# A change to a kernel

A Trainium2 kernel in raw Bass. Each change is traced through the code before it is run; then its result is given, and at the end why.

## The inputs

The reference program's inputs, by name, type and shape:

~~~text
L0_attn_encodings: float32 [1, 4096, 256]
L0_attn_attn_W: float32 [256, 768]
L0_attn_attn_b: float32 [768]
L0_attn_out_W: float32 [256, 256]
L0_attn_out_b: float32 [256]
L0_ffn_gate_w: float32 [256, 64]
L0_ffn_shared_gate_w: float32 [256, 1]
L0_ffn_shared_gate_up_w: float32 [256, 1024]
L0_ffn_shared_down_w: float32 [512, 256]
L0_ffn_expert_gate_up_w: float32 [64, 256, 256]
L0_ffn_expert_down_w: float32 [64, 128, 256]
L0_c: float32 [1, 256]
L0_wmod: float32 [256, 1536]
L1_attn_W_qkv: float32 [16, 256, 48]
L1_attn_W_out: float32 [16, 16, 256]
L1_ffn_gate_w: float32 [12, 256]
L1_ffn_expert_bias: float32 [12]
L1_ffn_w1: float32 [8, 512, 256]
L1_ffn_w2: float32 [8, 256, 512]
L1_c: float32 [1, 256]
L1_wmod: float32 [256, 1536]
~~~

## The kernel

This version passes the check below. Parts that the changes do not touch are left out, as marked.

~~~python
import concourse.bass as bass
import numpy as np
from concourse import mybir
from contextlib import ExitStack
F32 = mybir.dt.float32
BF16 = mybir.dt.bfloat16
I32 = mybir.dt.int32
U32 = mybir.dt.uint32
ALU = mybir.AluOpType
ACT = mybir.ActivationFunctionType
AX = mybir.AxisListType
P = 128
T = 4096
D = 256
KD = D // P
NT = T // P
CH = 512
NC = T // CH
TPC = CH // P
H = 16
HS = D // H
# ... lines 22 to 29 stand in the diff
LOOK = 12
SLOTS = 2 * QUADS
RING = 3
E0, I0, CAP, TOPK = 64, 128, 128, 8
IS = 512
ROW0 = D + E0
E1, EZ, F1 = 8, 4, 512
ET = E1 + EZ
class Env:
    pass
def new_sem(nc, e, name):
    e.sems.append(e.layer.enter_context(nc.semaphore(name)))
    return e.sems[-1]
def recycle_semaphores(nc, e):
    with nc.Block() as block:
        @block.sync
        def _(sp):
            for s in e.sems:
                sp.sem_clear(s)
    e.layer.close()
    e.sems = []
def settle(eng):
# ... lines 52 to 54 left out
def setup(nc, e, a):
    with ExitStack() as ctx:
        def sb(name, shape, dt=F32):
            return ctx.enter_context(nc.sbuf_tensor(name, shape, dt))
# ... lines 59 to 68 left out
        rows = ctx.enter_context(nc.psum_tensor("rows", [P, 10, D], F32))
# ... lines 70 to 75 left out
        with nc.Block() as block:
            @block.sync
            def _(sp):
                for l, c in enumerate((a.L0_c, a.L1_c)):
# ... lines 80 to 88 left out
                for l, w in enumerate((a.L0_wmod, a.L1_wmod)):
                    sp.dma_start(wmod[:, l, :, :], w.rearrange("(k p) n -> p k n", p=P)).then_inc(wmod_loaded, 16)
                xv = a.x.rearrange("(c t p) d -> c p t d", t=TPC, p=P)
                for c in range(NC):
                    sp.dma_start(e.X[:, c * TPC:(c + 1) * TPC, :], xv[c]).then_inc(x_loaded, 16)
                sp.wait_ge(x_loaded, 16 * NC)
            @block.gpsimd
            def _(pool):
                nc.gpsimd.memset(e.ident[:, :], 0.0).then_inc(pool_step, 1)
                nc.gpsimd.memset(e.mask_k[:, :], 0.0).then_inc(pool_step, 1)
# ... lines 99 to 105 left out
                nc.gpsimd.affine_select(out=e.mask_k[:, :], in_=e.mask_k[:, :], compare_op=ALU.is_ge, fill=MASKED,
# ... lines 107 to 115 left out
                nc.gpsimd.tensor_copy(e.ident_b[:, :], e.ident[:, :]).then_inc(const_made, 1)
# ... lines 117 to 121 left out
            def _(dve):
# ... lines 123 to 133 left out
                nc.vector.tensor_scalar(e.bias_qk[:, 0:KD], e.bias_qk[:, 0:KD], HS ** -0.5, None, ALU.mult)
# ... lines 135 to 139 left out
                nc.vector.tensor_copy(e.row_sb0[:, :], rows[:, 2, :])
                nc.vector.tensor_scalar(e.row_cb0[:, :], rows[:, 3, :], 1.0, None, ALU.add)
                nc.vector.tensor_copy(e.row_sb1[:, :], rows[:, 6, :])
                nc.vector.tensor_scalar(e.row_cb1[:, :], rows[:, 7, :], 1.0, None, ALU.add)
                for src, dst in ((0, e.row_ga0), (1, e.row_gb0), (4, e.row_ga1), (5, e.row_gb1)):
                    link(nc.vector.tensor_scalar(guard[:, 1, :], rows[:, src, :], 0.0, 2.0, ALU.is_ge, ALU.mult))
                    link(nc.vector.tensor_scalar(guard[:, 1, :], guard[:, 1, :], 1.0, None, ALU.subtract))
                    link(nc.vector.tensor_tensor(guard[:, 0, :], guard[:, 1, :], rows[:, src, :], ALU.mult))
                    link(nc.vector.tensor_scalar(guard[:, 0, :], guard[:, 0, :], 0.25, None, ALU.max))
                    link(nc.vector.tensor_tensor(dst[:, :], guard[:, 0, :], guard[:, 1, :], ALU.mult))
                link(nc.vector.tensor_tensor(e.row_ga1[:, :], e.row_ga1[:, :], rows[:, 8, :], ALU.mult))
# ... lines 151 to 154 left out
            def _(pe):
# ... lines 156 to 165 left out
                for j, (l, w) in enumerate(((0, 2), (0, 5), (0, 3), (0, 4), (1, 2), (1, 5), (1, 3), (1, 4))):
                    for k in range(KD):
                        nc.tensor.matmul(rows[:, j, :], c_rep[:, l, k, :], wmod[:, l, k, w * D:(w + 1) * D],
                                         start=(k == 0), stop=(k == KD - 1))
                for k in range(KD):
                    last = nc.tensor.matmul(rows[:, 8, :], e.ones[:, :], w_out1[:, k, :], start=(k == 0), stop=(k == KD - 1))
# ... lines 172 to 195 left out
def project(nc, e, l, w_qkv, bias_v):
    with ExitStack() as ctx:
        def sb(name, shape, dt=F32):
            return ctx.enter_context(nc.sbuf_tensor(f"{name}{l}", shape, dt))
        def ps(name, shape):
            return ctx.enter_context(nc.psum_tensor(f"{name}{l}", shape, F32))
# ... lines 202 to 210 left out
        tp = ps("tp", [P, KD, CH])
        qk = ps("qk", [P, 2, CH])
        vp = ps("vp", [P, 2, TPC // 2, D])
# ... lines 214 to 221 left out
        with nc.Block() as block:
            @block.sync
            def _(sp):
                sp.dma_start(w[:, :, :, :], w_qkv.rearrange("(k p) s n -> p s k n", p=P)).then_inc(w_loaded, 16)
                if bias_v is not None:
                    sp.dma_start(bv[:, :], bias_v.to_broadcast([P, D])).then_inc(w_loaded, 16)
                def body(i):
                    for u in range(2):
                        for m in range(M):
# ... lines 231 to 235 left out
                            sp.dma_start(dst[:, g * P:(g + 1) * P, bass.ds(i * 2 * CH + u * CH, CH)].rearrange("s r t -> r s t"),
# ... lines 237 to 242 left out
            def _(dve):
                if bias_v is None:
                    nc.vector.memset(bv[:, :], 0.0).then_inc(step, 1)
                    dve.wait_ge(step, 1)
                norm_stats(nc, e, dve, l, sem("norm_step"), stats_ready, root_done, lambda t: e.X[:, t, :])
                if bias_v is not None:
                    dve.wait_ge(w_loaded, 32)
                def normalise(i, u):
                    for t in range(TPC):
                        tile = i * 2 * TPC + u * TPC + t
                        nc.vector.tensor_scalar(xn[:, u, t, :], flat(e.X[:, bass.ds(tile, 1), :]),
                                                e.mv[:, bass.ds(tile, 1), 0], e.rstd[:, bass.ds(tile, 1)],
                                                ALU.subtract, ALU.mult).then_inc(xn_ready, 1)
# ... lines 256 to 258 left out
                with dve.Fori(0, NC // 2, 1) as i:
                    for u in range(2):
                        normalise(i, u)
                        for m in range(M):
                            rests(i, u, m)
                        for q in range(TPC // 2):
                            dve.wait_ge(v_ready, i * 2 * 2 + u * 2 + q + 1)
                            for r in range(2):
                                tile = i * 2 * TPC + u * TPC + q * 2 + r
                                nc.vector.tensor_tensor(
                                    e.V[:, :, bass.ds(tile, 1), :].rearrange("p h o c -> p h (o c)"),
# ... lines 270 to 272 left out
            def _(act):
                act.wait_ge(stats_ready, 1)
                nc.scalar.activation(e.root[:, :], e.var[:, :], ACT.Sqrt).then_inc(root_done, 1)
                with act.Fori(0, NC // 2, 1) as i:
                    for u in range(2):
# ... lines 278 to 281 left out
                        for m in range(M):
                            n = i * 2 * M + u * M + m
                            act.wait_ge(qk_ready, n + 1)
                            scale = HS ** -0.5 if m < KD else 1.0
# ... lines 286 to 304 left out
            def _(pe):
                pe.wait_ge(w_loaded, 16 if bias_v is None else 32)
# ... lines 307 to 325 left out
                            pe.wait_ge(v_taken, i * 2 * TPC + u * TPC)
                            for r in range(2):
                                t = q * 2 + r
                                for k in range(KD):
                                    last = nc.tensor.matmul(vp[:, q, r, :], hT[:, u, k, t * P:(t + 1) * P], w[:, 2, k, :],
                                                            start=(k == 0), stop=(k == KD - 1))
                            last.then_inc(v_ready, 1)
def chunk_plan():
    plan = []
    for h in range(2):
        for j in reversed(range(NC)):
            for u in range(j + 1):
                plan.append((h, j, u, u == 0, u == j))
    return plan
def attention(nc, e, l):
    plan = chunk_plan()
    with ExitStack() as ctx:
        def sb(name, shape, dt=F32):
            return ctx.enter_context(nc.sbuf_tensor(f"{name}_a{l}", shape, dt))
        def ps(name, shape):
            return ctx.enter_context(nc.psum_tensor(f"{name}_a{l}", shape, F32))
        def sem(name):
# ... lines 348 to 353 stand in the diff
        block_max = sb("block_max", [P, 2, TPC, NC])
        neg_max = sb("neg_max", [P, TPC])
# ... lines 356 to 363 stand in the diff
        out_ps = aux[:, CH // 2:CH // 2 + TPC * VC].rearrange("p (t c) -> p t c", t=TPC)
        loaded = [sem("loaded0"), sem("loaded1")]
        ones_set, v_staged = sem("ones_set"), sem("v_staged")
        scores_ready, exp_done, pv_done, acc_saved = sem("scores_ready"), sem("exp_done"), sem("pv_done"), sem("acc_saved")
        top_ready, top_taken = sem("top_ready"), sem("top_taken")
# ... lines 369 to 375 stand in the diff
            return (n // SLOTS) * CHUNKS + sum(1 for x in plan[:n % SLOTS] if x[4])
# ... lines 377 to 383 stand in the diff
                def load(p, head):
                    for n, (a, b) in enumerate(PAIRS):
                        sp.dma_start(q_stack[p][n * HS:(n + 1) * HS, :], e.q_heads[a, bass.ds(head, 1), :, :].rearrange("o r t -> (o r) t")
# ... lines 387 to 399 stand in the diff
            def _(pool):
                for p in range(2):
                    nc.gpsimd.memset(k_stack[p][SR:P, :], 1.0).then_inc(ones_set, 1)
                pool.wait_ge(ones_set, 2)
                nc.gpsimd.memset(v_head[:, :, :, HS:VC], 0.0).then_inc(ones_set, 1)
                pool.wait_ge(ones_set, 3)
                nc.gpsimd.memset(v_head[:, :, :, HS:HS + 1], 1.0).then_inc(ones_set, 1)
                def stage(p, head):
                    nc.gpsimd.tensor_copy(v_head[:, p, :, 0:HS], e.V[:, bass.ds(head, 1), :, :].rearrange("p o t c -> p (o t) c")
                                          ).then_inc(v_staged, 1)
                pool.wait_ge(ones_set, 4)
                stage(0, 0)
                stage(1, 1)
                with pool.Fori(0, ITERS - 1, 1) as i:
                    for p in range(2):
                        pool.wait_ge(pv_done, i * SLOTS + HEAD2 * (p + 1))
# ... lines 416 to 452 stand in the diff
                    if c:
                        pe.wait_ge(neg_rows_set, i * CHUNKS + c)
                    if outs is not None:
                        pe.wait_ge(out_taken, i * CHUNKS + outs)
                    for t in range(TPC):
                        last_mm = nc.tensor.transpose(neg_ps[SR:SR + PARTS, t * P:(t + 1) * P], neg_part[:, t, :], e.ident_b[:, :])
                    last_mm.then_inc(neg_rows_ready, 1)
                def outputs(i, c, rows):
                    pe.wait_ge(acc_saved, i * CHUNKS + c + 1)
                    pe.wait_ge(out_taken, i * CHUNKS + c)
                    pe.wait_ge(neg_rows_set, i * CHUNKS + rows)
                    for t in range(TPC):
                        last_mm = nc.tensor.matmul(out_ps[:, t, :], acc_sb[:, t * P:(t + 1) * P], e.sum4[:, :], start=True, stop=True)
# ... lines 466 to 472 stand in the diff
                            pe.wait_ge(v_staged, i * 2 + h + 1)
                    for kb in range(TPC):
                        c0 = P * kb if u == j and j else 0
                        last_mm = nc.tensor.matmul(acc[VC * kb:VC * (kb + 1), c0:CH], v_head[:, h, u * TPC + kb, :],
                                                   prob[:, n % RING, kb, c0:CH], start=first, stop=last, skip_group_check=True)
                    last_mm.then_inc(pv_done, 1)
# ... lines 479 to 504 stand in the diff
                def neg_rows_out(i, c):
# ... lines 506 to 517 stand in the diff
                        act.wait_ge(out_ready, i * CHUNKS + chunks_before(n))
                    nc.scalar.activation(acc_sb[:, :], acc[:, :], ACT.Copy).then_inc(acc_saved, 1)
                for n in range(LOOK - 2):
                    if plan[n][4]:
                        neg_rows_out(0, chunks_before(n))
                with act.Fori(0, ITERS, 1) as i:
# ... lines 524 to 531 stand in the diff
                            save(i, n - 1)
                    save(i, SLOTS - 1)
# ... lines 534 to 545 stand in the diff
                    if s == 0:
                        dve.wait_ge(top_taken, i * TPC * SLOTS + TPC * (n + 1))
                        if c:
                            dve.wait_ge(neg_rows_ready, i * CHUNKS + c)
                        nc.vector.tensor_reduce(neg_part[:, :, 0], block_max[:, j % 2, :, 0:j + 1], AX.X, ALU.max, negate=True)
                        nc.vector.tensor_reduce(neg_max[:, :], block_max[:, j % 2, :, 0:j + 1], AX.X, ALU.max, negate=True).then_inc(step, 1)
                    elif s == 1:
                        dve.wait_ge(step, seen + 1)
                        nc.vector.tensor_tensor(neg_rest[:, :], neg_max[:, :], neg_part[:, :, 0], ALU.subtract).then_inc(step, 1)
                    elif s == 2:
                        dve.wait_ge(step, seen + 2)
                        nc.vector.tensor_copy(neg_part[:, :, 1], neg_rest[:, :]).then_inc(step, 1)
                    else:
                        dve.wait_ge(step, seen + 3)
                        nc.vector.tensor_tensor(neg_part[:, :, 2], neg_rest[:, :], neg_part[:, :, 1], ALU.subtract).then_inc(neg_ready, 1)
                def normalise(i, c, s):
                    h, j = chunk_of(c)
                    if s == 0:
                        dve.wait_ge(out_ready, i * CHUNKS + c + 1)
                        nc.vector.reciprocal(recip[:, :], out_ps[:, :, HS]).then_inc(recip_done, 1)
                    else:
                        dve.wait_ge(recip_done, i * CHUNKS + c + 1)
                        nc.vector.tensor_tensor(e.O[:, j * TPC:(j + 1) * TPC, bass.ds((i * 2 + h) * HS, HS)],
# ... lines 569 to 580 stand in the diff
                    for n in range(SLOTS):
                        tops_down(i, n + LOOK, chunks_before(n - 2) if n > 1 and plan[n - 2][4] else None)
                    for c in (CHUNKS - 2, CHUNKS - 1):
                        normalise(i, c, 0)
                        normalise(i, c, 1)
def project_out(nc, e):
    with ExitStack() as ctx:
        def sem(name):
            return new_sem(nc, e, f"po_{name}")
        o_in = ctx.enter_context(nc.sbuf_tensor("o_in", [P, 2, TPC, D], F32))
        oT = ctx.enter_context(nc.sbuf_tensor("oT", [P, 2, KD, CH], F32))
        tp = ctx.enter_context(nc.psum_tensor("po_tp", [P, KD, CH], F32))
        y = ctx.enter_context(nc.psum_tensor("po_y", [P, 2, TPC, D], F32))
        staged, turned, oT_ready, y_ready, added = sem("staged"), sem("turned"), sem("oT"), sem("y"), sem("added")
        with nc.Block() as block:
            @block.gpsimd
            def _(pool):
                with pool.Fori(0, NC // 2, 1) as i:
                    for u in range(2):
                        pool.wait_ge(turned, i * 2)
                        nc.gpsimd.tensor_copy(o_in[:, u, :, :], e.O[:, bass.ds(i * 2 * TPC + u * TPC, TPC), :]).then_inc(staged, 1)
            @block.tensor
# ... lines 603 to 626 left out
            def _(dve):
                with dve.Fori(0, NC // 2, 1) as i:
                    for u in range(2):
                        dve.wait_ge(y_ready, i * 2 + u + 1)
                        x = e.X[:, bass.ds(i * 2 * TPC + u * TPC, TPC), :]
                        nc.vector.tensor_tensor(x, y[:, u, :, :], x, ALU.add).then_inc(added, 1)
def feed_norm(nc, e, l, gate_w, gate_bias, outs):
    with ExitStack() as ctx:
        def sb(name, shape, dt=F32):
            return ctx.enter_context(nc.sbuf_tensor(f"fn{l}_{name}", shape, dt))
        def ps(name, shape):
            return ctx.enter_context(nc.psum_tensor(f"fn{l}_{name}", shape, F32))
# ... lines 639 to 646 left out
        tp = ps("tp", [P, KD, CH])
        lg = ps("lg", [P, TPC, 128])
        turned_sel = ps("turned_sel", [P, CH])
# ... lines 650 to 656 left out
        xn_ready, turned, hT_ready, rows_ready, lg_ready, lg_taken = sem("xn"), sem("turned"), sem("hT"), sem("rows"), sem("lg"), sem("lg_taken")
# ... lines 658 to 661 left out
        NL = 1 if gate_bias is None else 2
        with nc.Block() as block:
            @block.sync
            def _(sp):
                sp.dma_start(gw[:, :, :], gate_w.rearrange("(k p) n -> p k n", p=P)).then_inc(ld, 16)
                if gate_bias is not None:
                    sp.dma_start(gb[:, :], gate_bias).then_inc(ld, 16)
                if l == 0:
                    table = e.table.rearrange("(c t p) w -> c p t w", t=TPC, p=P)
                    with sp.Fori(0, NC // 2, 1) as i:
                        for u in range(2):
                            sp.wait_ge(rows_ready, i * 2 + u + 1)
                            sp.dma_start(table[bass.ds(i * 2 + u, 1), :, :, 0:D].rearrange("o p t w -> (o p) t w"), row_h[:, u, :, :]).then_inc(stored, 16)
                    sp.wait_ge(stored, 16 * NC)
            @block.vector
            def _(dve):
                norm_stats(nc, e, dve, l, sem("norm_step"), stats_ready, root_done, lambda t: e.X[:, t, :])
# ... lines 679 to 683 left out
                with dve.Fori(0, NC // 2, 1) as i:
                    for u in range(2):
                        dve.wait_ge(rows_ready, i * 2)
                        dve.wait_ge(turned, i * 2)
                        for t in range(TPC):
                            tile = i * 2 * TPC + u * TPC + t
                            nc.vector.tensor_scalar(xn[:, u, t, :], flat(e.X[:, bass.ds(tile, 1), :]), e.mv[:, bass.ds(tile, 1), 0],
                                                    e.rstd[:, bass.ds(tile, 1)], ALU.subtract, ALU.mult).then_inc(xn_ready, 1)
                        dve.wait_ge(lg_ready, i * 2 + u + 1)
                        logits = e.logits[:, bass.ds(i * 2 * TPC + u * TPC, TPC), :]
                        nc.vector.tensor_copy(logits, lg[:, :, 0:G]).then_inc(lg_taken, 1)
                        if l == 0:
# ... lines 696 to 703 left out
                            nc.vector.tensor_tensor(e.chosen[:, bass.ds(i * 2 * TPC + u * TPC, TPC), :], lg[:, :, 0:E0], left[:, :, :], ALU.not_equal).then_inc(scaled, 1)
                            dve.wait_ge(scaled, i * 2 + u + 1)
                            dve.wait_ge(sel_turned, i * 2)
                            nc.vector.tensor_tensor(sel[:, u, :, :], e.chosen[:, bass.ds(i * 2 * TPC + u * TPC, TPC), :],
                                                    rank[:, bass.ds(i * 2 * TPC + u * TPC, TPC)].rearrange("p (t o) -> p t o", o=1).to_broadcast([P, TPC, E0]),
                                                    ALU.mult).then_inc(sel_ready, 1)
            @block.gpsimd
            def _(pool):
                if l == 0:
                    nc.gpsimd.iota(rank_i[:, :], [[-P, NT]], base=T, channel_multiplier=-1).then_inc(rank_ready, 1)
                with pool.Fori(0, NC // 2, 1) as i:
                    for u in range(2):
# ... lines 716 to 719 left out
                        else:
                            dst = e.H[:, bass.ds(i * 2 * TPC + u * TPC, TPC), :]
# ... lines 722 to 727 left out
            def _(act):
                act.wait_ge(stats_ready, 1)
                nc.scalar.activation(e.root[:, :], e.var[:, :], ACT.Sqrt).then_inc(root_done, 1)
                with act.Fori(0, NC // 2, 1) as i:
                    for u in range(2):
                        act.wait_ge(turned, i * 2 + u + 1)
                        act.wait_ge(lg_ready, i * 2)
                        for k in range(KD):
                            nc.scalar.activation(hTc[:, u, k, :], tp[:, k, :], ACT.Identity,
                                                 bias=e.col[:, sb_ + k:sb_ + k + 1], scale=e.col[:, cb + k:cb + k + 1]).then_inc(hT_ready, 1)
                            nc.scalar.activation(e.hT[:, k, bass.ds(i * 2 * CH + u * CH, CH)], tp[:, k, :], ACT.Identity,
                                                 bias=e.col[:, sb_ + k:sb_ + k + 1], scale=e.col[:, cb + k:cb + k + 1]).then_inc(hT_ready, 1)
                        if l == 0:
                            act.wait_ge(sel_turned, i * 2 + u + 1)
                            nc.scalar.activation(e.order[E0 * u:E0 * (u + 1), bass.ds(i * CH, CH)], turned_sel[E0 * u:E0 * (u + 1), :], ACT.Copy).then_inc(order_ready, 1)
            @block.tensor
            def _(pe):
                pe.wait_ge(ld, 16 * NL)
                with pe.Fori(0, NC // 2, 1) as i:
                    for u in range(2):
# ... lines 748 to 757 left out
                        for t in range(TPC):
                            for k in range(KD):
                                last = nc.tensor.matmul(lg[:, t, 0:G], hTc[:, u, k, t * P:(t + 1) * P], gw[:, k, :],
                                                        start=(k == 0), stop=(k == KD - 1 and gate_bias is None))
                            if gate_bias is not None:
# ... lines 763 to 771 left out
def shared_expert(nc, e, a):
    with ExitStack() as ctx:
        def sb(name, shape, dt=F32):
            return ctx.enter_context(nc.sbuf_tensor(f"se_{name}", shape, dt))
        def ps(name, shape):
            return ctx.enter_context(nc.psum_tensor(f"se_{name}", shape, F32))
# ... lines 778 to 790 left out
        first = sb("first", [E0, CAP])
        slot_f = sb("slot_f", [P, 2, E0])
        shared_y = sb("shared_y", [P, 2, TPC, D])
        up = ps("up", [P, 2, 2, CH])
        y = ps("y", [P, TPC, D])
        tk = ps("tk", [P, E0])
# ... lines 797 to 800 left out
        with nc.Block() as block:
            @block.sync
            def _(sp):
# ... lines 804 to 808 left out
                with sp.Fori(0, NC, 1) as i:
                    sp.wait_ge(x_ready, i + 1)
                    sp.dma_start(xs[bass.ds(i, 1)].rearrange("o p t d -> (o p) t d"), e.X[:, bass.ds(i * TPC, TPC), :]).then_inc(stored, 16)
# ... lines 812 to 817 left out
            def _(dve):
# ... lines 819 to 825 left out
                link(nc.vector.tensor_reduce(small[:, 0, :], experts, AX.X, ALU.max))
# ... lines 827 to 829 left out
                link(nc.vector.tensor_reduce(small[:, 1, :], weight[:, :, :], AX.X, ALU.add))
# ... lines 831 to 835 left out
                with dve.Fori(0, NC // 2, 1) as i:
                    for u in range(2):
                        for f in range(FT):
# ... lines 839 to 841 left out
                            if f % 2 == 0:
# ... lines 843 to 850 left out
                                nc.vector.tensor_copy(cand[:, bass.ds(i * 2 * rounds * 8 + r * 8, 8)], eight[:, r, :]).then_inc(found, 1)
                        dve.wait_ge(y_ready, i * 2 + u + 1)
                        for t in range(TPC):
                            tile = i * 2 * TPC + u * TPC + t
                            nc.vector.scalar_tensor_tensor(shared_y[:, u, t, :], y[:, t, :], sig[:, bass.ds(tile, 1)], e.row_gb0[:, :],
                                                           ALU.mult, ALU.mult).then_inc(y_taken, 1)
                        x = e.X[:, bass.ds(i * 2 * TPC + u * TPC, TPC), :]
# ... lines 858 to 860 left out
                for r in range(CAP // 8):
                    link(nc.vector.max(first[:, r * 8:(r + 1) * 8], both[:, :, :]))
                    link(nc.vector.match_replace(both[:, :, :], first[:, r * 8:(r + 1) * 8], both[:, :, :], 0.0))
                dve.wait_ge(tk_ready, 1)
                link(nc.vector.tensor_scalar(slot_f[:, 0, :], tk[:, :], -1.0, float(T), ALU.mult, ALU.add))
                link(nc.vector.tensor_scalar(slot_f[:, 1, :], slot_f[:, 0, :], float(T - 1), None, ALU.min))
# ... lines 867 to 869 left out
            def _(act):
                act.wait_ge(softmax_in, 1)
                nc.scalar.activation(weight[:, :, :], weight[:, :, :], ACT.Exp).then_inc(softmax_ex, 1)
# ... lines 873 to 881 left out
            def _(pe):
                pe.wait_ge(ld, 32)
                with pe.Fori(0, NC // 2, 1) as i:
                    for u in range(2):
                        for f in range(FT):
                            m = u * FT + f
                            pe.wait_ge(a_ready, i * 2 * FT + max(m - 1, 0))
                            for s in range(2):
                                for k in range(KD):
                                    last = nc.tensor.matmul(up[:, m % 2, s, :], wu[:, k, s * IS + f * P:s * IS + (f + 1) * P],
                                                            e.hT[:, k, bass.ds(i * 2 * CH + u * CH, CH)], start=(k == 0), stop=(k == KD - 1))
# ... lines 893 to 900 left out
                nc.tensor.transpose(tk[:, :], first[:, :], e.ident[0:E0, 0:E0]).then_inc(tk_ready, 1)
def routed_experts(nc, e, a):
    R = 4
    with ExitStack() as ctx:
        def sb(name, shape, dt=F32):
            return ctx.enter_context(nc.sbuf_tensor(f"re_{name}", shape, dt))
        def ps(name, shape):
            return ctx.enter_context(nc.psum_tensor(f"re_{name}", shape, F32))
# ... lines 909 to 912 left out
        rows = sb("rows", [P, R, ROW0])
# ... lines 914 to 920 left out
        tp = ps("tp", [P, 2, KD, CAP])
        up = ps("up", [P, 2, 2 * I0])
        ta = ps("ta", [P, 2, CAP])
        y = ps("y", [P, 2, D])
# ... lines 925 to 929 left out
        with nc.Block() as block:
            @block.sync
            def _(sp):
                with sp.Fori(0, E0 // R, 1) as i:
                    for r in range(R):
                        sp.wait_ge(y_ready, i * R)
                        sp.dma_start(wu[:, r, :, :], a.L0_up[bass.ds(i * R + r, 1)].rearrange("o (k p) n -> p (o k) n", p=P)).then_inc(w_loaded[r], 16)
                        sp.dma_start(wd[:, r, :], a.L0_down[bass.ds(i * R + r, 1)].rearrange("o p n -> (o p) n")).then_inc(w_loaded[r], 16)
            @block.gpsimd
            def _(pool):
                with pool.Fori(0, E0 // R, 1) as i:
                    for r in range(R):
                        nc.gpsimd.tensor_copy(at[:, r, 0:1], e.from_token[:, bass.ds(i * R + r, 1)]).then_inc(at_ready, 1)
                        pool.wait_ge(at_ready, i * 2 * R + 2 * r + 1)
                        nc.gpsimd.tensor_copy(at[:, r, 1:2], e.to_token[:, bass.ds(i * R + r, 1)]).then_inc(at_ready, 1)
                        pool.wait_ge(at_ready, i * 2 * R + 2 * r + 2)
                        settle(pool)
                        pool.indirect_dma_start(out=rows[:, r, :], out_offset=None, in_=e.table,
                                                in_offset=bass.IndirectOffsetOnAxis(ap=at[:, r, 0:1], axis=0)).then_inc(gathered[r], 16)
                    for r in range(R):
# ... lines 950 to 952 left out
                        pool.indirect_dma_start(out=e.x_dram, out_offset=bass.IndirectOffsetOnAxis(ap=at[:, r, 1:2], axis=0),
                                                in_=add[:, r, :], in_offset=None, bounds_check=T - 1, oob_is_err=False,
# ... lines 955 to 957 left out
            def _(pe):
                def turn(i, r):
                    pe.wait_ge(gathered[r], i * 16 + 16)
                    pe.wait_ge(rT_ready, i * R + max(r - 1, 0))
                    for k in range(KD):
                        last = nc.tensor.transpose(tp[:, r % 2, k, :], rows[:, r, k * P:(k + 1) * P], e.ident[:, :])
# ... lines 964 to 990 left out
            def _(dve):
                with dve.Fori(0, E0 // R, 1) as i:
                    for r in range(R):
                        dve.wait_ge(gathered[r], i * 16 + 16)
                        nc.vector.tensor_copy(w[:, r, :], rows[:, r, bass.ds(i * R + (D + r), 1)]).then_inc(w_ready, 1)
# ... lines 996 to 1001 left out
def reload_x(nc, e, by_sixteen):
    with nc.semaphore("reloaded%d" % by_sixteen) as reloaded, nc.Block() as block:
        @block.sync
        def _(sp):
            if by_sixteen:
                xv = e.x_dram.rearrange("(g p c) d -> p g c d", p=P, c=HS)
                for g in range(NT // HS):
                    sp.dma_start(e.X[:, g * HS:(g + 1) * HS, :], xv[:, g]).then_inc(reloaded, 16)
                sp.wait_ge(reloaded, 16 * (NT // HS))
            else:
                xv = e.x_dram.rearrange("(c t p) d -> c p t d", t=TPC, p=P)
                for c in range(NC):
                    sp.dma_start(e.X[:, c * TPC:(c + 1) * TPC, :], xv[c]).then_inc(reloaded, 16)
                sp.wait_ge(reloaded, 16 * NC)
def mixed_residual(nc, e):
    with ExitStack() as ctx:
        part = ctx.enter_context(nc.sbuf_tensor("mixed", [P, 2, HS, D], F32))
        scaled = [new_sem(nc, e, f"mix_scaled{g}") for g in range(2)]
        with nc.Block() as block:
            def work(eng, ops, g):
                o = e.O[:, :, :].rearrange("p (j g) (n c) -> p g c n j", g=2, n=H)[:, g]
                for c in range(HS):
                    row = e.row_ga1[:, :].rearrange("p (n j) -> p n j", n=H)
                    ops.tensor_tensor(part[:, g, c, :].rearrange("p (n j) -> p n j", n=H), o[:, c], row, ALU.mult).then_inc(scaled[g], 1)
                eng.wait_ge(scaled[g], HS)
                x = e.X[:, g * HS:(g + 1) * HS, :]
                ops.tensor_tensor(x, x, part[:, g], ALU.add).then_inc(scaled[g], 1)
                eng.wait_ge(scaled[g], HS + 1)
# ... lines 1030 to 1035 left out
def feed_experts(nc, e, a):
    with ExitStack() as ctx:
        def sb(name, shape, dt=F32):
            return ctx.enter_context(nc.sbuf_tensor(f"fe_{name}", shape, dt))
        def ps(name, shape):
            return ctx.enter_context(nc.psum_tensor(f"fe_{name}", shape, F32))
# ... lines 1042 to 1057 left out
        hid = ps("hid", [P, FT, CH])
        y = ps("y", [P, 2, TPC, D])
        loaded = [sem("loaded0"), sem("loaded1")]
        ids_made, chain, gap_ready, share_ready, weights_ready = sem("ids"), sem("chain"), sem("gap"), sem("share"), sem("weights")
        hid_ready, a_ready, y_ready, y_taken, done, stored = sem("hid"), sem("a"), sem("y"), sem("y_taken"), sem("done"), sem("stored")
        out_v = a.out.rearrange("(g p c) d -> p g c d", p=P, c=HS)
        with nc.Block() as block:
            @block.sync
            def _(sp):
                def load(p, ex):
                    sp.dma_start(w1[:, p, :, :], a.L1_w1[bass.ds(ex, 1)].rearrange("o (k p) f -> p (o k) f", p=P)).then_inc(loaded[p], 16)
                    sp.dma_start(w2[:, p, :, :], a.L1_w2[bass.ds(ex, 1)].rearrange("o (k p) d -> p (o k) d", p=P)).then_inc(loaded[p], 16)
# ... lines 1070 to 1075 left out
                for t in range(NT // TPC):
                    g, c = (t * TPC) // HS, (t * TPC) % HS
# ... lines 1078 to 1084 left out
            def _(dve):
# ... lines 1086 to 1111 left out
                link(nc.vector.tensor_reduce(zero[:, :], weight[:, :, E1:ET], AX.X, ALU.add))
# ... lines 1113 to 1116 left out
                with dve.Fori(0, E1 // 2, 1) as i:
                    for p in range(2):
                        for c in range(NC):
# ... lines 1120 to 1122 left out
                            for t in range(TPC):
                                acc = e.H[:, c * TPC + t, :]
                                nc.vector.scalar_tensor_tensor(acc, y[:, c % 2, t, :], weight[:, c * TPC + t, bass.ds(i * 2 + p, 1)], acc,
                                                               ALU.mult, ALU.add).then_inc(y_taken, 1)
                dve.wait_ge(y_taken, E1 * NC * TPC)
                for c in range(NC):
# ... lines 1129 to 1132 left out
                    nc.vector.tensor_tensor(acc, acc, e.X[:, c * TPC:(c + 1) * TPC, :], ALU.add).then_inc(done, 1)
# ... lines 1134 to 1147 left out
            def _(pe):
# ... lines 1149 to 1165 left out
                with pe.Fori(0, E1 // 2, 1) as i:
                    for p in range(2):
                        pe.wait_ge(loaded[p], i * 32 + 32)
# ... lines 1169 to 1173 left out
def program(nc, a, stop=99):
    e = Env()
    with ExitStack() as ctx:
# ... lines 1177 to 1179 left out
        def sb(name, shape, dt=F32):
            return ctx.enter_context(nc.sbuf_tensor(name, shape, dt))
        def dram(name, shape, dt=F32):
            return nc.dram_tensor(name, shape, dt, kind="Internal").ap()
        e.X = sb("X", [P, NT, D])
        e.ident, e.ident_b = sb("ident", [P, P]), sb("ident_b", [P, P], BF16)
        e.ones, e.sum4 = sb("ones", [P, P]), sb("sum4", [P, VC])
        e.mask_k, e.mask_q = sb("mask_k", [P, P], BF16), sb("mask_q", [P, CH + P], BF16)
# ... lines 1188 to 1193 left out
        e.q_dram, e.k_dram = dram("q_parts", (PARTS, D, T), BF16), dram("k_parts", (PARTS, D, T), BF16)
        e.table, e.x_dram = dram("table", (T, ROW0)), dram("x_after", (T, D))
        e.q_heads = e.q_dram.rearrange("s (h r) t -> s h r t", r=HS)
        e.k_heads = e.k_dram.rearrange("s (h r) t -> s h r t", r=HS)
        setup(nc, e, a)
        with ExitStack() as att:
            e.V = att.enter_context(nc.sbuf_tensor("V", [P, H, NT, HS], F32))
# ... lines 1201 to 1208 left out
        if stop == 3:
            return dump(nc, e, a, e.X)
        with ExitStack() as ffn:
            e.hT = ffn.enter_context(nc.sbuf_tensor("hT_0", [P, KD, T], F32))
            e.logits = ffn.enter_context(nc.sbuf_tensor("logits_0", [P, NT, E0 + 1], F32))
            e.chosen = ffn.enter_context(nc.sbuf_tensor("chosen", [P, NT, E0], F32))
            e.order = ffn.enter_context(nc.sbuf_tensor("order", [P, T // 2], F32))
# ... lines 1216 to 1219 left out
            if stop == 4:
                return dump(nc, e, a, e.X)
# ... lines 1222 to 1224 left out
        if stop == 5:
            return dump(nc, e, a, e.X)
        with ExitStack() as att:
            e.V = att.enter_context(nc.sbuf_tensor("V1", [P, H, NT, HS], F32))
# ... lines 1229 to 1233 left out
        if stop == 6:
            return dump(nc, e, a, e.X, True)
        with ExitStack() as ffn:
            e.hT = ffn.enter_context(nc.sbuf_tensor("hT_1", [P, KD, T], F32))
            e.H = ffn.enter_context(nc.sbuf_tensor("H_1", [P, NT, D], F32))
# ... lines 1239 to 1241 left out
def dump(nc, e, a, src, by_sixteen=False):
    with nc.semaphore("dumped") as dumped, nc.Block() as block:
        @block.sync
        def _(sp):
            if src is None:
                sp.dma_start(a.out.rearrange("(t p) (h c) -> p h t c", p=P, h=H)[:, 0], e.V[:, 0]).then_inc(dumped, 16)
            elif by_sixteen:
                for g in range(2):
                    sp.dma_start(a.out.rearrange("(g p c) d -> p g c d", p=P, c=HS)[:, g], src[:, g * HS:(g + 1) * HS, :]).then_inc(dumped, 16)
# ... lines 1251 to 1254 left out
def lay_out(x):
    def qkv_heads(w):
        return np.ascontiguousarray(w.reshape(-1, H, 3, HS).transpose(0, 2, 1, 3).reshape(-1, 3, D))
    return {
# ... lines 1259 to 1268 left out
        "L1_gate_w": np.ascontiguousarray(x["L1_ffn_gate_w"].T), "L1_bias": x["L1_ffn_expert_bias"].reshape(1, ET),
# ... lines 1270 to 1275 left out
def kernel(**inputs):
# ... lines 1277 to 1285 left out
    a.out = nc.dram_tensor("out_0", (T, D), F32, kind="ExternalOutput").ap()
    program(nc, a)
    r = _run(nc, [arrays], core_ids=[0])
    return r.results[0]["out_0"].reshape(1, T, D)
~~~

## The check

Each version is built for the chip and then run in the instruction-level simulator with its race detector on. The run must end, and the outputs must be finite and agree with the reference within bounds. A version can fail by a data race, a semaphore race, a deadlock, NaN or inf, wrong values, a read of memory that it has not written, or a refusal by the build. The simulator fills memory that was never written with NaN and refuses most reads of bytes that still belong to an earlier tile.

## Change 1, to the kernel above

~~~diff
--- before.py
+++ after.py
@@ -22,8 +22,10 @@
 EPS = 1e-5
 MASKED = -1e30
 PARTS = 3
-PAIRS = [(0, 0), (1, 0), (2, 0), (0, 1), (1, 1), (0, 2)]
+PAIRS = [(0, 0), (1, 0), (0, 1), (1, 1), (2, 0), (0, 2)]
+LEAD = 4
 SR = len(PAIRS) * HS
+LR = LEAD * HS
 MR = SR + PARTS
 VC = 32
 QUADS = NC * (NC + 1) // 2
@@ -348,6 +350,8 @@
             return new_sem(nc, e, f"at{l}_{name}")
         q_stack = [sb(f"q_stack{p}", [P, T], BF16) for p in range(2)]
         k_stack = [sb(f"k_stack{p}", [P, T], BF16) for p in range(2)]
+        q_high = [sb(f"q_high{p}", [P, T // 2], BF16) for p in range(2)]
+        k_high = [sb(f"k_high{p}", [P, T], BF16) for p in range(2)]
         v_head = sb("v_head", [P, 2, NT, VC])
         prob = sb("prob", [P, RING, TPC, CH])
         acc_sb = sb("acc_sb", [P, CH])
@@ -356,8 +360,8 @@
         neg_rest = sb("neg_rest", [P, TPC])
         neg_part = sb("neg_part", [P, TPC, PARTS], BF16)
         recip = sb("recip", [P, TPC])
-        scores = ps("scores", [P, 2, 2, CH])
-        tops = ps("tops", [P, 2, CH])
+        scores = ps("scores", [P, 3, CH])
+        tops = ps("tops", [P, 3, CH])
         acc = ps("acc", [P, CH])
         aux = ps("aux", [P, CH])
         neg_ps = aux[:, 0:CH // 2].bitcast(BF16)
@@ -369,7 +373,8 @@
         neg_ready, neg_rows_ready, neg_rows_set = sem("neg_ready"), sem("neg_rows_ready"), sem("neg_rows_set")
         out_ready, out_taken = sem("out_ready"), sem("out_taken")
         recip_done, step = sem("recip_done"), sem("step")
-        LOADS = 2 * len(PAIRS) * 16
+        LOADS = 2 * (len(PAIRS) + LEAD) * 16
+        TILE_ORDER = (0, 2, 1, 3)
         ITERS = H // 2
         CHUNKS = 2 * NC
         def chunks_before(n):
@@ -377,7 +382,7 @@
         def chunk_of(c):
             return (c // NC) % 2, NC - 1 - c % NC
         HEAD2 = QUADS
-        assert SLOTS % RING == 0 and not any(plan[LOOK - d][4] for d in (1, 2, 3))
+        assert SLOTS % RING == 0 and TPC * SLOTS % 3 == 0 and not any(plan[LOOK - d][4] for d in (1, 2, 3))
         with nc.Block() as block:
             @block.sync
             def _(sp):
@@ -387,13 +392,20 @@
                                      ).then_inc(loaded[p], 16)
                         sp.dma_start(k_stack[p][n * HS:(n + 1) * HS, :], e.k_heads[b, bass.ds(head, 1), :, :].rearrange("o r t -> (o r) t")
                                      ).then_inc(loaded[p], 16)
+                        if n < LEAD:
+                            rows = slice(P - LR + n * HS, P - LR + (n + 1) * HS)
+                            sp.dma_start(q_high[p][rows, :].rearrange("r (j t) -> r j t", j=NC),
+                                         e.q_heads[a, bass.ds(head, 1), :, :].rearrange("o r (j s t) -> (o r) j s t", j=NC, s=2)[:, :, 1, :]
+                                         ).then_inc(loaded[p], 16)
+                            sp.dma_start(k_high[p][rows, :], e.k_heads[b, bass.ds(head, 1), :, :].rearrange("o r t -> (o r) t")
+                                         ).then_inc(loaded[p], 16)
                 load(0, 0)
                 load(1, 1)
                 with sp.Fori(0, ITERS - 1, 1) as i:
                     for p in range(2):
-                        sp.wait_ge(scores_ready, i * 2 * SLOTS + 2 * (HEAD2 * (p + 1)))
+                        sp.wait_ge(scores_ready, i * TPC * SLOTS + TPC * (HEAD2 * (p + 1)))
                         load(p, i * 2 + 2 + p)
-                sp.wait_ge(scores_ready, (ITERS - 1) * 2 * SLOTS + 2 * HEAD2)
+                sp.wait_ge(scores_ready, (ITERS - 1) * TPC * SLOTS + TPC * HEAD2)
                 load(0, 0)
                 sp.wait_ge(loaded[0], LOADS * (ITERS + 1))
             @block.gpsimd
@@ -416,37 +428,42 @@
                         stage(p, i * 2 + 2 + p)
             @block.tensor
             def _(pe):
-                def main_scores(i, n, half):
+                def main_scores(i, n, blocks):
                     h, j, u, first, last = plan[n % SLOTS]
-                    if n > 0:
-                        pe.wait_ge(exp_done, i * 2 * SLOTS + 2 * n + half - 1)
-                    if half == 0 and first:
+                    if 0 in blocks and first:
                         pe.wait_ge(neg_rows_set, i * CHUNKS + chunks_before(n) + 1)
-                    for b in range(2):
-                        kb = 2 * half + b
+                    for kb in blocks:
+                        m = TPC * n + kb
+                        if m >= 3:
+                            pe.wait_ge(exp_done, i * TPC * SLOTS + m - 2)
                         diag = u == j
                         c0 = P * kb if diag and j else 0
-                        last_mm = nc.tensor.matmul(scores[:, half, b, c0:CH],
+                        last_mm = nc.tensor.matmul(scores[:, m % 3, c0:CH],
                                                    k_stack[h][0:MR, u * CH + kb * P:u * CH + (kb + 1) * P],
                                                    q_stack[h][0:MR, j * CH + c0:(j + 1) * CH], start=True, stop=not diag)
                         if diag:
                             m0 = P * kb if j else 0
-                            last_mm = nc.tensor.matmul(scores[:, half, b, m0:P * (kb + 1)], e.ident_b[:, :],
+                            last_mm = nc.tensor.matmul(scores[:, m % 3, m0:P * (kb + 1)], e.ident_b[:, :],
                                                        e.mask_q[:, CH - (P * kb - m0):CH + P], start=False, stop=True)
-                    last_mm.then_inc(scores_ready, 1)
-                def top_scores(i, n, t):
+                        last_mm.then_inc(scores_ready, 1)
+                def top_scores(i, n, pair):
                     h, j, u, first, last = plan[n % SLOTS]
-                    m = 4 * n + t
+                    m = TPC * n + 2 * pair
                     if m >= 2:
                         pe.wait_ge(top_taken, i * TPC * SLOTS + m - 1)
-                    if t == 0 and j == NC - 1 and first:
+                    if pair == 0 and j == NC - 1 and first:
                         pe.wait_ge(loaded[h], i * LOADS + (n // SLOTS + 1) * LOADS)
                     diag = u == j
-                    width = P * (t + 1) if diag else CH
-                    last_mm = nc.tensor.matmul(tops[:, m % 2, 0:width], q_stack[h][0:SR, j * CH + t * P:j * CH + (t + 1) * P],
-                                               k_stack[h][0:SR, u * CH:u * CH + width], start=True, stop=not diag)
+                    low, high = TILE_ORDER[2 * pair:2 * pair + 2]
+                    width = [P * (t + 1) if diag else CH for t in (low, high)]
+                    nc.tensor.matmul(tops[:, m % 3, 0:width[0]], q_stack[h][0:LR, j * CH + low * P:j * CH + (low + 1) * P],
+                                     k_stack[h][0:LR, u * CH:u * CH + width[0]], start=True, stop=not diag)
+                    q0 = j * (CH // 2) + (high - 2) * P
+                    last_mm = nc.tensor.matmul(tops[:, (m + 1) % 3, 0:width[1]], q_high[h][P - LR:P, q0:q0 + P],
+                                               k_high[h][P - LR:P, u * CH:u * CH + width[1]], start=True, stop=not diag)
                     if diag:
-                        last_mm = nc.tensor.matmul(tops[:, m % 2, t * P:width], e.ident_b[:, :], e.mask_k[:, :], start=False, stop=True)
+                        for b, t in enumerate((low, high)):
+                            last_mm = nc.tensor.matmul(tops[:, (m + b) % 3, t * P:width[b]], e.ident_b[:, :], e.mask_k[:, :], start=False, stop=True)
                     last_mm.then_inc(top_ready, 1)
                 def neg_rows(i, c, outs):
                     pe.wait_ge(neg_ready, i * CHUNKS + c + 1)
@@ -466,7 +483,7 @@
                     last_mm.then_inc(out_ready, 1)
                 def weigh(i, n):
                     h, j, u, first, last = plan[n]
-                    pe.wait_ge(exp_done, i * 2 * SLOTS + 2 * n + 2)
+                    pe.wait_ge(exp_done, i * TPC * SLOTS + TPC * (n + 1))
                     if first:
                         pe.wait_ge(acc_saved, i * CHUNKS + chunks_before(n))
                         if j == NC - 1:
@@ -479,26 +496,26 @@
                 pe.wait_ge(ones_set, 4)
                 pe.wait_ge(loaded[1], LOADS)
                 for n in range(LOOK):
-                    for t in range(TPC):
-                        top_scores(0, n, t)
+                    for pair in range(2):
+                        top_scores(0, n, pair)
                     if n >= 2 and plan[n - 2][4]:
                         neg_rows(0, chunks_before(n - 2), None)
-                main_scores(0, 0, 0)
-                main_scores(0, 0, 1)
+                main_scores(0, 0, (0, 1, 2, 3))
                 with pe.Fori(0, ITERS, 1) as i:
                     for n in range(SLOTS):
                         ahead = n + LOOK
-                        main_scores(i, n + 1, 0)
+                        main_scores(i, n + 1, (0, 1))
                         top_scores(i, ahead, 0)
-                        main_scores(i, n + 1, 1)
+                        if n < SLOTS - 1:
+                            main_scores(i, n + 1, (2, 3))
                         top_scores(i, ahead, 1)
-                        top_scores(i, ahead, 2)
                         if plan[(ahead - 2) % SLOTS][4]:
                             neg_rows(i, chunks_before(ahead - 2), chunks_before(max(n - 1, 0)))
                         weigh(i, n)
-                        top_scores(i, ahead, 3)
                         if n > 0 and plan[n - 1][4]:
                             outputs(i, chunks_before(n - 1), chunks_before(ahead - 1))
+                        if n == SLOTS - 1:
+                            main_scores(i, n + 1, (2, 3))
                     outputs(i, CHUNKS - 1, chunks_before(SLOTS + LOOK - 2))
             @block.scalar
             def _(act):
@@ -506,12 +523,13 @@
                     act.wait_ge(neg_rows_ready, i * CHUNKS + c + 1)
                     h, j = chunk_of(c)
                     nc.scalar.activation(q_stack[h][SR:SR + PARTS, j * CH:(j + 1) * CH], neg_ps[SR:SR + PARTS, :], ACT.Copy).then_inc(neg_rows_set, 1)
-                def exps(i, n, half):
+                def exps(i, n):
                     h, j, u, first, last = plan[n % SLOTS]
-                    act.wait_ge(scores_ready, i * 2 * SLOTS + 2 * n + half + 1)
-                    c0 = 2 * P if u == j and j and half else 0
-                    nc.scalar.activation(prob[:, n % RING, 2 * half:2 * half + 2, c0:CH], scores[:, half, :, c0:CH], ACT.Exp
-                                         ).then_inc(exp_done, 1)
+                    for kb in range(TPC):
+                        m = TPC * n + kb
+                        act.wait_ge(scores_ready, i * TPC * SLOTS + m + 1)
+                        c0 = P * kb if u == j and j else 0
+                        nc.scalar.activation(prob[:, n % RING, kb, c0:CH], scores[:, m % 3, c0:CH], ACT.Exp).then_inc(exp_done, 1)
                 def save(i, n):
                     act.wait_ge(pv_done, i * SLOTS + n + 1)
                     if chunks_before(n):
@@ -524,8 +542,7 @@
                     for n in range(SLOTS):
                         if n >= RING:
                             act.wait_ge(pv_done, i * SLOTS + n - RING + 1)
-                        exps(i, n, 0)
-                        exps(i, n, 1)
+                        exps(i, n)
                         if n and plan[(n + LOOK - 3) % SLOTS][4]:
                             neg_rows_out(i, chunks_before(n + LOOK - 3))
                         if n and plan[n - 1][4]:
@@ -534,12 +551,13 @@
             @block.vector
             def _(dve):
                 CHAIN = 3
-                def top(i, n, t):
+                def top(i, n, s):
                     h, j, u, first, last = plan[n % SLOTS]
-                    m = 4 * n + t
-                    dve.wait_ge(top_ready, i * TPC * SLOTS + m + 1)
+                    m, t = TPC * n + s, TILE_ORDER[s]
+                    if s % 2 == 0:
+                        dve.wait_ge(top_ready, i * 2 * SLOTS + m // 2 + 1)
                     width = P * (t + 1) if u == j else CH
-                    nc.vector.tensor_reduce(block_max[:, j % 2, t, u:u + 1], tops[:, m % 2, 0:width], AX.X, ALU.max).then_inc(top_taken, 1)
+                    nc.vector.tensor_reduce(block_max[:, j % 2, t, u:u + 1], tops[:, m % 3, 0:width], AX.X, ALU.max).then_inc(top_taken, 1)
                 def negate(i, n, s):
                     j, c = plan[n % SLOTS][1], chunks_before(n)
                     seen = i * CHUNKS * CHAIN + CHAIN * c
@@ -569,12 +587,12 @@
                                                 out_ps[:, :, 0:HS], recip[:, :].rearrange("p (t o) -> p t o", o=1).to_broadcast([P, TPC, HS]),
                                                 ALU.mult).then_inc(out_taken, 1)
                 def tops_down(i, n, out_chunk):
-                    for t in range(TPC):
-                        top(i, n, t)
+                    for s in range(TPC):
+                        top(i, n, s)
                         if n and plan[(n - 1) % SLOTS][4]:
-                            negate(i, n - 1, t)
-                        if out_chunk is not None and t < 2:
-                            normalise(i, out_chunk, t)
+                            negate(i, n - 1, s)
+                        if out_chunk is not None and s < 2:
+                            normalise(i, out_chunk, s)
                 for n in range(LOOK):
                     tops_down(0, n, None)
                 with dve.Fori(0, ITERS, 1) as i:
~~~

### Trace

1. Hunks in order.
 - Constants: `PAIRS` is reordered; `LEAD = 4` gives `LR = 64`; SR stays 96 and MR 99.
 - New SBUF: `q_high` (2 × [128, 2048] bf16) and `k_high` (2 × [128, 4096] bf16).
 - PSUM: `scores` goes from [P, 2, 2, CH] to [P, 3, CH], and `tops` from 2 to 3 banks.
 - `LOADS` grows, `TILE_ORDER` is new, and the assert gains `TPC * SLOTS % 3 == 0`.
 - SP: four extra q and four extra k loads per head; the `scores_ready` thresholds count TPC per slot.
 - PE: `main_scores` works per block with `exp_done` at `m - 2`; `top_scores` works per pair; `weigh` has a new threshold; the loop is reordered.
 - ACT: `exps` issues four activations per slot, each incrementing `exp_done`.
 - DVE: `top` waits once per pair and follows `TILE_ORDER`.

2. Space. `scores` 3 + `tops` 3 + `acc` 1 + `aux` 1 = 8 banks of 2 KiB, the same eight as before (4 + 2 + 1 + 1). SBUF grows by 2 × 4 KiB + 2 × 8 KiB = 24 KiB per partition. The named large tensors are X 32, V 32, stacks 32, `prob` 24 and `v_head` 8 KiB. O's declaration is left out; at [P, NT, D] it would be 32 more. That is about 184 KiB with the growth, against roughly 208 usable; the total cannot be formed exactly. The assert holds: 72 % 3 = 0 and 288 % 3 = 0.

3. Are the new loads counted and shaped correctly? Each head issues 12 + 8 = 20 DMAs, 320 in increments, and `LOADS = 2 * (6 + 4) * 16` = 320. Rows are 64 + 16n to 80 + 16n for n = 0..3, covering 64..127. The q source splits 4096 as j = 8, s = 2, t = 256 and takes s = 1, matching a destination of 8 × 256. The read `q0 = j * 256 + (high - 2) * 128` with high 2 or 3 lands in that half. Only rows 64..127 of the high tensors are read, all loaded, and `pe.wait_ge(loaded[h], ...)` precedes them.

4. May a reload overwrite operands still in use? The wait is `i * 288 + 4 * 36 * (p + 1)`. The last main score of the head precedes that count, and its top scores run 12 slots earlier on PE. The Trainium skill's TensorE page says matmuls start and complete in program order, so the count covers both readers.

5. Do two row tiles meet in one `tops` bank? The low matmul (rows 0..63) writes bank m % 3 and the high one (rows 64..127) writes (m + 1) % 3, which differ. The next pair writes (m + 2) % 3 and m % 3, after `top_taken >= m + 1`, so tops 0..m are drained. Both banks are free. The mask matmuls use all 128 rows and follow on the same queue. The operands start at partition 64 on both sides, a legal row tile.

6. DVE count. PE increments `top_ready` twice per slot; `top` waits at `m // 2 + 1` for even s: slot 0 gives 1 and 2, slot 12 gives 25 and 26. The second tile of a pair needs no wait, since the increment sits on the pair's last matmul and DVE is in order. Pair 1 waits `top_taken >= 4n + 1`, which needs only s = 0, read before any `negate`. Slot 36: DVE's negate of slot 35 waits for slot 34's `neg_rows`, which PE issues after pair 1 of slot 36; pair 1 needs just top (36, 0). No cycle there.

7. Does dropping two pairs from the tops spoil the values? The subtracted maximum only shifts the exponent; the main scores still use all 96 rows, and `v_head` column HS supplies the matching denominator. The omitted (2,0) and (0,2) terms are the smallest split products. Values stay sound.

8. `prob` coverage: `exps` writes `prob[:, n % RING, kb, c0:CH]` with `c0 = P * kb` on the diagonal for j > 0, and `weigh` reads the identical range. It waits `4 * (n + 1)` exps, all blocks of the slot.

9. Scores ring, early trips. Block m waits `exp_done >= m - 2`, so block m - 3, the last user of the bank, has been read. Prologue: m = 0..2 have no wait, and m = 3 waits for 1. ACT first performs `neg_rows_out(0, 0)` (slot 7 is last), whose rows PE produced at n = 9; then exp 0 follows. The prologue proceeds.

10. Middle trip, n = 20. Blocks m = 84..87 wait for 82, 83, 84, 85. The last asks for the first exp of slot 21, while PE is still in trip 20. Before that exp, ACT performs `save(i, 19)` only if slot 19 is last (it is not), and waits `pv_done` 19, met by `weigh(18)`. Scores for block 84 have already been issued. At n = 21, save of slot 20 needs `weigh(20)` and the earlier outputs, both issued in prior trips. Middle trips move.

11. Loop end, n = 71. `main_scores(i, 72, (0, 1))` gives m = 288, 289, waiting 286 and 287, available from slot 71. Blocks 2 and 3 are moved behind `weigh` and `outputs`. m = 290 waits 288. m = 291 waits `i * 288 + 289`, the first exp of slot 72. For i < 7, ACT must first do `save(i, 70)` and `save(i, 71)`: `pv_done` 72 comes from `weigh(71)`, and `out_ready` 15 from `outputs` of slot 70, both issued ahead of the deferred call. Then `exps(i + 1, 0)` supplies count 289.

12. And for the last i = 7? The call `main_scores(i, n + 1, (2, 3))` is guarded only by `n == SLOTS - 1`, not by i. m = 291 makes PE wait for 7 × 288 + 289 = 2305. ACT increments once per kb in `exps`, over `act.Fori(0, ITERS, 1)` and `for n in range(SLOTS)`: 8 × 72 × 4 = 2304. After that loop come only `save(i, SLOTS - 1)` and then `@block.vector`; ACT has no closing exp. The count is one short for ever. The old form waited `2 * 72 + 1 - 1` = 144 per trip, exactly available, so the surplus slot was harmless there.

13. Consequence: PE never reaches `outputs(i, CHUNKS - 1, ...)`, so `out_ready` stays at 127 of 128, and DVE's closing `normalise(i, 15, 0)` waits too. The block cannot end.

14. Ranking. Steps 2 to 10 show no race, bad shape or unwritten read before this point. The short count is schedule-independent and occurs in the first attention call, at its last Fori trip. The forecast is a hang with PE waiting on `exp_done` at 2305 when only 2304 increments exist.

Verdict before the run: it deadlocks (chance of passing: 3 in 100).

### Result

The version deadlocked.

~~~text
DeadlockException: Deadlock detected!
simulate(): machine quiescent with 8 timeline(s) still parked — deadlock:
  The program has branches, so an instruction said to be still to come may never run.
  Core 0: PE is stuck at I-3698 (Matmult, kernel.py:441): at0_exp_done (Sem132) is 2304 and must be >= 2305. Everything found on this core that adds to it has run; ACT I-5190 (Activation, kernel.py:532) is the last in program order.
  Core 0: SP is stuck at I-6519 (EventSemaphore, just after kernel.py:393): barrier_Pool_Activation_PE_DVE_SP_release (Sem97) is 0 and must be >= 1. PL I-6522 (EventSemaphore) would add 4, but comes 1 instruction after I-6521, where PL is stuck; 12 more instructions would add to it.
  Core 0: DVE is stuck at I-6498 (Reciprocal, kernel.py:583): at0_out_ready (Sem140) is 127 and must be >= 128. PE I-1600 (Matmult, kernel.py:482) adds 1 on each pass of its loop, and PE is stuck in that loop at I-3698; 15 more instructions would add to it.
  Core 0: ACT is stuck at I-6513 (EventSemaphore): barrier_Pool_Activation_PE_DVE_SP_release (Sem97) is 0 and must be >= 1. PL I-6522 (EventSemaphore) would add 4, but comes 1 instruction after I-6521, where PL is stuck; 12 more instructions would add to it.
  Core 0: PL is stuck at I-6521 (EventSemaphore): barrier_Pool_Activation_PE_DVE_SP_gather (Sem96) is 2 and must be >= 4. SP I-6690 (Drain, just before kernel.py:684) w
~~~

## Trying a fix

Step 12 found it: PE waits for `exp_done` 2305, block 291 at i = 7, while ACT ends at 2304. Block 3 of the next slot 0 must move into that next trip, so the last trip asks for at most 2304; block 2 can stay.

~~~diff
--- before.py
+++ after.py
@@ -501,8 +501,10 @@
                     if n >= 2 and plan[n - 2][4]:
                         neg_rows(0, chunks_before(n - 2), None)
-                main_scores(0, 0, (0, 1, 2, 3))
+                main_scores(0, 0, (0, 1, 2))
                 with pe.Fori(0, ITERS, 1) as i:
                     for n in range(SLOTS):
                         ahead = n + LOOK
+                        if n == 0:
+                            main_scores(i, 0, (3,))
                         main_scores(i, n + 1, (0, 1))
                         top_scores(i, ahead, 0)
@@ -516,5 +518,5 @@
                             outputs(i, chunks_before(n - 1), chunks_before(ahead - 1))
                         if n == SLOTS - 1:
-                            main_scores(i, n + 1, (2, 3))
+                            main_scores(i, n + 1, (2,))
                     outputs(i, CHUNKS - 1, chunks_before(SLOTS + LOOK - 2))
             @block.scalar
~~~

Block 290 waits for 2304, which ACT supplies. Block 3 waits for i * 288 + 1 at the head of each trip; ACT reaches that exp after `save(i - 1, 71)`, whose inputs PE has already issued. Blocks keep their order and banks, so the reload counts still hold, and PSUM and SBUF are unchanged. The remaining risk is a fault in the wrong-value check, or a later part of the kernel, that the deadlock hid; it looks small. Chance of passing: 89 in 100.

The patched version passed the check.

The run confirms that the patched version ends, in both attention calls, with right values and no race reported; it was not run on a chip. The patch cures the fault: the excess wait is gone, with no count loosened. Its three edits, printed in two hunks, were run only together. It changes one order: block 3 of a next trip's slot 0 is now issued after `outputs(i, CHUNKS - 1, ...)`. Blocks 288 to 290 of the last trip are still computed and never read.

## Why change 1 failed

A surplus slot may wait only for increments that its producer still makes on the last trip or after its loop. The rule is the code's arithmetic, confirmed by the message. Before the change, the surplus slot asked `exp_done` only for counts from exps of its own trip, which ACT always performed. A chip would hang too: the Trainium skill's page on debugging hangs lists unsatisfiable semaphore waits as a cause.

The trace in hindsight. The forecast of a hang was right. Steps 12 and 13 decided it, and both hold. Step 4 is off by one: trip n issues the main scores of slot n + 1 and the tops of slot n + 12, so the tops lead the main scores by 11 slots, not 12; its conclusion stands. Step 7 rests partly on left-out lines, since the forming of `q_parts` and `k_parts` is not printed. Step 10 omits the `neg_rows_out` that ACT runs at n = 20, because plan[29] is last. Its rows are issued by PE in trip 19, so that trip still moves. The failing run settles that seven iterations, and the last one up to block 291, ran through. The patched version keeps the layout of `tops`, `q_high` and `k_high`, so the check accepts what steps 3 to 8 examined, the values included.

To carry over. When a software-pipelined loop issues a surplus slot past its end and the ring is re-divided, recompute that slot's wait on the last iteration and compare it with the total of all increments the producer ever makes.
